# A change to a kernel

A Trainium2 kernel in raw Bass. Each change is traced through the code before it is run; then its result is given, and at the end why.

## The inputs

From the reference program:

~~~python
kernel_name = 'mk_metaformer_d1_conv_nchw256_r4_0c400a'
_drawn_inputs = setup_inputs
def setup_inputs(seed: int=0):
    np.random.seed(seed)
    _w = jnp.asarray
    def _rec_inputs():
        import jax
        import jax.numpy as jnp
        _gk = jax.random.key(seed)
        x = -0.0003957 + 1 * jax.random.normal(jax.random.fold_in(_gk, 1), (16, 64, 56, 56), jnp.float32)
        return x
    x = _rec_inputs()
    def _L0_conv_setup():
        import jax, jax.numpy as jnp
        import numpy as np
        B, C, H, W = (16, 64, 56, 56)
        K = 7
        G = 16
        RR = 4
        CR = C // RR
        EPS = 1e-05
        key = jax.random.key(seed)
        ks = jax.random.split(key, 7)
        s1 = 1.0 / np.sqrt(C)
        s2 = 1.0 / np.sqrt(CR)
        return {'x': jax.random.normal(ks[0], (B, C, H, W), jnp.float32), 'w1': jax.random.uniform(ks[1], (CR, C), jnp.float32, -s1, s1), 'b1': jax.random.uniform(ks[2], (CR,), jnp.float32, -s1, s1), 'gamma': jnp.ones((CR,), jnp.float32), 'beta': jnp.zeros((CR,), jnp.float32), 'w2': jax.random.uniform(ks[3], (K * K * G, CR), jnp.float32, -s2, s2), 'b2': jax.random.uniform(ks[4], (K * K * G,), jnp.float32, -s2, s2)}
    _L0_conv_all = _L0_conv_setup()
    _L0_conv_in = {k: v for k, v in _L0_conv_all.items() if k in ('w1', 'b1', 'gamma', 'beta', 'w2', 'b2')}
    del _L0_conv_all
    def _L0_ffn_setup():
        import jax, jax.numpy as jnp
        import numpy as np
        TOP_K = 2
        key = jax.random.key(seed)
        ks = jax.random.split(key, 4)
        B, L, D, H, E = (8, 1024, 64, 256, 8)
        s = 0.02
        return {'x': jax.random.normal(ks[0], (B, L, D), jnp.float32), 'Wg': jax.random.normal(ks[1], (D, E), jnp.float32) * s, 'bg': jnp.zeros((E,), jnp.float32), 'W1': jax.random.normal(ks[2], (E, D, H), jnp.float32) * s, 'b1': jnp.zeros((E, H), jnp.float32), 'W2': jax.random.normal(ks[3], (E, H, D), jnp.float32) * s, 'b2': jnp.zeros((E, D), jnp.float32)}
    _L0_ffn_all = _L0_ffn_setup()
    _L0_ffn_in = {k: v for k, v in _L0_ffn_all.items() if k in ('Wg', 'bg', 'W1', 'b1', 'W2', 'b2')}
    del _L0_ffn_all
    return {'x': x, 'L0_conv_w1': _L0_conv_in['w1'], 'L0_conv_b1': _L0_conv_in['b1'], 'L0_conv_gamma': _L0_conv_in['gamma'], 'L0_conv_beta': _L0_conv_in['beta'], 'L0_conv_w2': _L0_conv_in['w2'], 'L0_conv_b2': _L0_conv_in['b2'], 'L0_ffn_Wg': _L0_ffn_in['Wg'], 'L0_ffn_bg': _L0_ffn_in['bg'], 'L0_ffn_W1': _L0_ffn_in['W1'], 'L0_ffn_b1': _L0_ffn_in['b1'], 'L0_ffn_W2': _L0_ffn_in['W2'], 'L0_ffn_b2': _L0_ffn_in['b2']}
def setup_inputs(seed=0):
    import zlib
    import numpy as np
    out = dict(_drawn_inputs(seed))
    spreads = {'L0_conv_gamma': (1.0, 0.2),
     'L0_conv_beta': (0.0, 0.1),
     'L0_ffn_bg': (0.0, 0.496),
     'L0_ffn_b1': (0.0, 0.8),
     'L0_ffn_b2': (0.0, 0.368)}
    factors = {'L0_conv_b1': 8.0, 'L0_ffn_Wg': 2.804, 'L0_ffn_W1': 8.0, 'L0_ffn_W2': 7.475}
    for name, (base, spread) in spreads.items():
        noise = np.random.default_rng([zlib.crc32(name.encode()), seed]).standard_normal(out[name].shape)
        drawn = base * np.exp(spread * noise) if base else spread * noise
        out[name] = jnp.asarray(drawn.astype(out[name].dtype))
    for name, factor in factors.items():
        out[name] = (out[name] * factor).astype(out[name].dtype)
    return out
~~~

## The kernel

This version passes the check below. Parts that the changes do not touch are left out, as marked.

~~~python
from contextlib import ExitStack
import concourse.bass as bass
from concourse import mybir
F32 = mybir.dt.float32
F32R = mybir.dt.float32r
ALU = mybir.AluOpType
ACT = mybir.ActivationFunctionType
AX_X = mybir.AxisListType.X
P = 128
B, C, H, W = 16, 64, 56, 56
HW = H * W
K = 7
PAD = K // 2
G = 16
D = C // G
CR = 16
F = CR + 1
E = 8
HID = 256
HB = E * HID // P
EPS_C, EPS_BN, EPS_T = 1e-6, 1e-5, 1e-5
PARITY = 2
P8 = B // PARITY
T = 392
TR = T // W
UNIT = 2 * T
UNITS = HW // UNIT
SUB = 98
NSUB = UNIT // SUB
WP = 64
KR = 16
KP = KR * K
STRIPS = 5
OUT0 = (0, 13, 23, 33, 43)
NOUT = (13, 10, 10, 10, 13)
IN0 = (0, 10, 20, 30, 40)
ROWS = (7, 5, 5, 5, 7)
MROWS = max(ROWS)
MF = MROWS * F
TL = 40
TAP0 = 13
BAND0 = TAP0 - NOUT[0] + 1
BAND_AT = (3, 3, 3, 3, 0)
BN = (3 + 2 * MROWS) * F
SUMS = ((0, 1), (2, 3), (4,))
SUM_AT = (0, 13, 0, 10, 0)
STORES = (((0, 13, 0), (13, 10, 13)), ((23, 20, 0),), ((43, 13, 0),))
STORE_AT = (1, 2, 3)
PICK0 = SUM_AT[1] + NOUT[1] - 1
CH = 4
CN = D * 2 * W
XS_H = C * P8 * WP
XS_SIZE = PARITY * H * XS_H
V_J = TL * F
V_G = K * V_J
V_SIZE = G * V_G
def before(it, k, per, lag):
    return (it, k - lag) if k >= lag else (it - 1, k - lag + per)
def stands(it, k, per, total):
    return not isinstance(it, int) or 0 <= it * per + k < total
def rounds(eng, total, per, tail, step):
    for k in range(per):
        step(0, k)
    with eng.Fori(1, total // per) as it:
        for k in range(per):
            step(it, k)
    for k in range(tail):
        step(total // per, k)
def wait_count(eng, sem, count):
    if not isinstance(count, int) or count > 0:
        eng.wait_ge(sem, count)
def metaformer_block(nc, x, conv_w1, conv_b1, gamma, beta, conv_w2, conv_b2,
                     wg, bg, w1, b1, w2, b2, out):
    xs = nc.dram_tensor("xs", (XS_SIZE + WP,), F32)
    rs = nc.dram_tensor("rs", (H, F, PARITY, P8, W), F32)
    vf = nc.dram_tensor("vf", (V_SIZE,), F32)
    co = nc.dram_tensor("co", (PARITY, C, H, P8, W), F32)
    with ExitStack() as kept:
        ident = kept.enter_context(nc.sbuf_tensor("ident", [P, P], F32))
        affine = kept.enter_context(nc.sbuf_tensor("affine", [MF, 2], F32))
        ident_r = kept.enter_context(nc.sbuf_tensor("ident_r", [P, P], F32R))
        sel = kept.enter_context(nc.sbuf_tensor("sel", [P, E, C], F32R))
# ... lines 83 to 86 left out
def norm_stage(nc, x, conv_w1, conv_b1, gamma, beta, conv_w2, conv_b2, xs, rs, vf, ident, affine,
               ident_r, sel):
    STEPS = P8 * UNITS
    PER = 2 * UNITS
    PAIR_ROWS = H // UNITS
    GROUPS = 2
    with ExitStack() as ctx:
        def sb(name, shape, dt=F32):
            return ctx.enter_context(nc.sbuf_tensor(name, shape, dt))
        def ps(name, shape):
            return ctx.enter_context(nc.psum_tensor(name, shape, F32))
        def sem(name):
            return ctx.enter_context(nc.semaphore(name))
# ... lines 100 to 134 left out
        x_in = [sem(f"x_in{i}") for i in range(2)]
# ... lines 136 to 157 left out
        WEIGHTS = 2 + 8 + 2
        CLEARED = 15
# ... lines 160 to 171 left out
            def step(it, k):
                j, v = before(it, k, PER, 3)
                if v % 2 == 1 and stands(j, v, PER, STEPS):
                    pair = j * 2 + v // UNITS
                    grp = v // 2 % GROUPS
                    sp.wait_ge(rt_done, j * (PER // 2) + v // 2 + 1)
                    for q in range(4):
                        row = (4 * grp + q) * TR
                        for i in range(PARITY):
                            dst = rs[row:row + TR, 0:CR, i, bass.ds(pair, 1), :]
                            sp.dma_start(dst.rearrange("h c u w -> c h (u w)"),
                                         rt[grp][32 * q + CR * i:32 * q + CR * (i + 1), :]
                                         .rearrange("c (h w) -> c h w", h=TR)).then_inc(rs_out[grp], 16)
                if v % UNITS == UNITS - 1 and stands(j, v, PER, STEPS):
                    pair, slot = j * 2 + v // UNITS, v // UNITS
                    sp.wait_ge(normed, j * PER + v + 1)
                    for i in range(PARITY):
                        sp.dma_start(xs_map[i][:, :, bass.ds(pair * WP, WP)],
                                     xpad[slot][C * i:C * (i + 1), :, :]).then_inc(xs_out[slot], 16)
                    if isinstance(j, int) and j * 2 + slot + 2 >= P8:
                        return
                    sp.wait_ge(centered, j * PER + v + 1)
                    sp.dma_start(xin[slot][:, :], x_pairs[bass.ds(pair + 2, 1)]
                                 .rearrange("u p n -> p (u n)")).then_inc(x_in[slot], 16)
# ... lines 196 to 284 left out
            def step(it, k):
                if stands(it, k, PER, STEPS):
                    center_and_square(it, k)
                a = before(it, k, PER, 1)
                if stands(*a, PER, STEPS):
                    deviation(*a)
                a = before(it, k, PER, 3)
                if stands(*a, PER, STEPS):
                    r_tiles(*a)
# ... lines 294 to 348 left out
            def step(it, k):
                if stands(it, k, PER, STEPS):
                    center_unit(it, k)
                a = before(it, k, PER, 1)
                if stands(*a, PER, STEPS):
                    variances(*a)
                a = before(it, k, PER, 3)
                if stands(*a, PER, STEPS):
                    reduce_channels(*a)
                a = before(it, k, PER, 2)
                if stands(*a, PER, STEPS):
                    widen(*a)
# ... lines 361 to 400 left out
            def step(it, k):
                a = before(it, k, PER, 2)
                if stands(*a, PER, STEPS):
                    normalise(*a)
                a = before(it, k, PER, 1)
                if stands(*a, PER, STEPS):
                    reciprocals(*a)
                a = before(it, k, PER, 3)
                if stands(*a, PER, STEPS):
                    statistics(*a)
# ... lines 411 to 438 left out
def conv_stage(nc, xs, rs, vf, co, affine):
    STEPS = G * PARITY
    PER = 2 * PARITY
    XN = D * P8 * WP
    NU = STRIPS * CH
    ZR, XR, PR = 3, 4, 2
    with ExitStack() as ctx:
        def sb(name, shape, dt=F32):
            return ctx.enter_context(nc.sbuf_tensor(name, shape, dt))
        def sem(name):
            return ctx.enter_context(nc.semaphore(name))
        r_all = sb("r_all", [MF, STRIPS, 2, PARITY, P8 * W])
        pick = sb("pick", [MF, PICK0 + 32])
        xq = [sb(f"xq{i}", [KP, XN]) for i in range(XR)]
        xq_hi = [sb(f"xq_hi{i}", [KP, XN], F32R) for i in range(XR)]
        xq_lo = [sb(f"xq_lo{i}", [KP, XN], F32R) for i in range(XR)]
        band = [sb(f"band{i}", [KP, BN]) for i in range(2)]
        band_hi = [sb(f"band_hi{i}", [KP, BN], F32R) for i in range(2)]
        band_lo = [sb(f"band_lo{i}", [KP, BN], F32R) for i in range(2)]
        prod = [sb(f"prod{i}", [MF, CH, 2, CN]) for i in range(PR)]
        ob = [sb(f"ob{i}", [P, CN]) for i in range(2)]
        z_ps = [ctx.enter_context(nc.psum_tensor(f"z_ps{i}", [P, 2, 512], F32)) for i in range(ZR)]
        o_ps = [ctx.enter_context(nc.psum_tensor(f"o_ps{i}", [P, 512], F32)) for i in range(2)]
        r_in = [sem(f"r_in{i}") for i in range(STRIPS)]
        r_ready = sem("r_ready")
        pick_own = sem("pick_own")
        x_in = [sem(f"xq_in{i}") for i in range(XR)]
        band_in = [sem(f"band_in{i}") for i in range(2)]
        x_hi = sem("x_hi")
        x_lo = sem("x_lo")
        b_hi = sem("b_hi")
        b_lo = sem("b_lo")
        z_done = sem("z_done")
        weighted = sem("weighted")
        summed = sem("summed")
        ob_done = sem("ob_done")
        ob_out = [sem(f"ob_out{i}") for i in range(2)]
        block = ctx.enter_context(nc.Block())
        def strip(it, k, r):
            return (it * PER + k) * STRIPS + r
        @block.sync
        def _(sp):
            def load_maps(it, k, r):
                slot = (k * STRIPS + r) % XR
                wait_count(sp, x_lo, strip(it, k, r) - XR + 1)
                top, par = IN0[r], k % PARITY
                rows = xs[0:XS_SIZE].rearrange("(i h g x) -> i h g x", i=PARITY, h=H, g=G)[
                    par, top:top + KR, bass.ds(it * 2 + k // PARITY, 1), :]
                src = bass.AP(rows.tensor, rows.offset, [[XS_H, KR], [1, K], [1, XN]])
                sp.dma_start(xq[slot][:, :], src).then_inc(x_in[slot], 16)
            def load_band(it, k):
                slot = k // PARITY
                wait_count(sp, b_lo, it * 2 + slot - 1)
                rows = vf[0:V_SIZE].rearrange("(g v) -> g v", g=G)[bass.ds(it * 2 + slot, 1), :]
                src = bass.AP(rows.tensor, rows.offset + BAND0 * F, [[F, KR], [V_J, K], [1, BN]])
                sp.dma_start(band[slot][:, :], src).then_inc(band_in[slot], 16)
            def store(it, k, s):
                n = (it * PER + k) * len(SUMS) + s
                slot = (k * len(SUMS) + s) % 2
                sp.wait_ge(ob_done, n + 1)
                for h0, rows, at in STORES[s]:
                    for q in range(CH):
                        dst = co[k % PARITY].rearrange("(g d) h p w -> g h d (p w)", g=G)
                        dst = dst[bass.ds(it * 2 + k // PARITY, 1), h0:h0 + rows, :, 2 * q * W:2 * (q + 1) * W]
                        sp.dma_start(dst.rearrange("u h d w -> h (u d) w"),
                                     ob[slot][32 * q + at:32 * q + at + rows, :]
                                     .rearrange("p (d w) -> p d w", d=D)).then_inc(ob_out[slot], 16)
            def step(it, k):
                own = stands(it, k, PER, STEPS)
                a = before(it, k, PER, 1)
                if own and k % PARITY == 0:
                    load_band(it, k)
                for r in range(STRIPS):
                    if own:
                        load_maps(it, k, r)
                    if isinstance(it, int) and it == 0 and k == 0:
                        for m in range(2):
                            for j in range(ROWS[r]):
                                h = OUT0[r] + max(NOUT[r] - 1 - (m * ROWS[r] + j), 0)
                                sp.dma_start(r_all[F * j:F * j + CR, r, m, :, :],
                                             rs[h, 0:CR].rearrange("f i p w -> f i (p w)")
                                             ).then_inc(r_in[r], 16)
                            sp.dma_start(r_all[CR:F * (ROWS[r] - 1) + F:F, r, m, :, :],
                                         rs[0:ROWS[r], CR].rearrange("f i p w -> f i (p w)")
                                         ).then_inc(r_in[r], 16)
                    if stands(*a, PER, STEPS) and r in STORE_AT:
                        store(*a, STORE_AT.index(r))
            rounds(sp, STEPS, PER, 1, step)
            for i in range(2):
                sp.wait_ge(ob_out[i], sum(len(STORES[n % len(SUMS)]) for n in range(i, STEPS * len(SUMS), 2))
                           * CH * 16)
        @block.gpsimd
        def _(pool):
            pool.memset(pick[:, :], 0.0).then_inc(pick_own, 1)
            for f in range(F):
                cols = pick[:, PICK0 + 1 - MROWS:PICK0 + 1]
                pool.wait_ge(pick_own, f + 1)
                pool.affine_select(out=cols, in_=cols, compare_op=ALU.not_equal, fill=1.0,
                                   base=-(F * (MROWS - 1) + f), pattern=[[F, MROWS]],
                                   channel_multiplier=1).then_inc(pick_own, 1)
            def step(it, k):
                if k % PARITY == 0:
                    slot = k // PARITY
                    pool.wait_ge(b_hi, it * 2 + slot + 1)
                    wait_count(pool, z_done, (it * PER + k - 2) * NU)
                    pool.tensor_tensor(band_lo[slot][:, :], band[slot][:, :],
                                       band_hi[slot][:, :].bitcast(F32), ALU.subtract).then_inc(b_lo, 1)
                for r in range(STRIPS):
                    n, slot = strip(it, k, r), (k * STRIPS + r) % XR
                    pool.wait_ge(x_hi, n + 1)
                    wait_count(pool, z_done, (n - XR + 1) * CH)
                    pool.tensor_tensor(xq_lo[slot][:, :], xq[slot][:, :],
                                       xq_hi[slot][:, :].bitcast(F32), ALU.subtract).then_inc(x_lo, 1)
            rounds(pool, STEPS, PER, 0, step)
        @block.scalar
        def _(act):
            def split_band(it, k):
                slot = k // PARITY
                act.wait_ge(band_in[slot], it * 16 + 16)
                wait_count(act, z_done, (it * PER + k - 2) * NU)
                nc.scalar.activation(band_hi[slot][:, :], band[slot][:, :], ACT.Copy).then_inc(b_hi, 1)
            def split_maps(it, k, r):
                n, slot = strip(it, k, r), (k * STRIPS + r) % XR
                uses = (k * STRIPS + r) // XR
                act.wait_ge(x_in[slot], (it * (PER * STRIPS // XR) + uses + 1) * 16)
                wait_count(act, z_done, (n - XR + 1) * CH)
                nc.scalar.activation(xq_hi[slot][:, :], xq[slot][:, :], ACT.Copy).then_inc(x_hi, 1)
            def evacuate(it, k, s):
                n = (it * PER + k) * len(SUMS) + s
                slot = (k * len(SUMS) + s) % 2
                act.wait_ge(summed, n + 1)
                in_round = sum(len(STORES[i % len(SUMS)]) for i in range(slot, PER * len(SUMS), 2))
                so_far = sum(len(STORES[i % len(SUMS)]) for i in range(slot, k * len(SUMS) + s, 2))
                wait_count(act, ob_out[slot], (it * in_round + so_far) * CH * 16)
                nc.scalar.activation(ob[slot][:, :], o_ps[slot][:, 0:CN], ACT.Copy).then_inc(ob_done, 1)
            def step(it, k):
                own = stands(it, k, PER, STEPS)
                a = before(it, k, PER, 1)
                if own and k % PARITY == 0:
                    split_band(it, k)
                for r in range(STRIPS):
                    if own:
                        split_maps(it, k, r)
                    if isinstance(it, int) and it == 0 and k == 0:
                        act.wait_ge(r_in[r], 2 * (ROWS[r] + 1) * 16)
                        rows = slice(0, F * ROWS[r])
                        nc.scalar.activation(r_all[rows, r, :, :, :], r_all[rows, r, :, :, :], ACT.Relu,
                                             scale=affine[rows, 0:1], bias=affine[rows, 1:2]).then_inc(r_ready, 1)
                    for s in range(len(SUMS)):
                        if r == (SUMS[s][-1] + 2) % STRIPS:
                            b = (it, k) if SUMS[s][-1] + 2 < STRIPS else a
                            if stands(*b, PER, STEPS):
                                evacuate(*b, s)
            rounds(act, STEPS, PER, 1, step)
        @block.tensor
        def _(pe):
            pe.wait_ge(pick_own, F + 1)
            def filters(it, k, r, q):
                n, slot = it * PER + k, (k * STRIPS + r) % XR
                u = r * CH + q
                bank = u % ZR
                last = u - ZR if u >= ZR else max(i for i in range(NU) if i % ZR == bank) - NU
                wait_count(pe, weighted, n * NU + last + 1)
                maps = [part[slot][:, :].rearrange("p (d i w) -> p d i w", d=D, i=P8)[
                    :, :, 2 * q:2 * q + 2, 0:W] for part in (xq_hi, xq_lo)]
                rows = ROWS[r] * F
                for m in range(2):
                    zt = z_ps[bank][0:rows, m, 0:CN]
                    at = BAND_AT[r] * F + m * rows
                    hi, lo = (part[k // PARITY][:, at:at + rows] for part in (band_hi, band_lo))
                    nc.tensor.matmul(zt, hi, maps[0], start=True, stop=False)
                    nc.tensor.matmul(zt, hi, maps[1], start=False, stop=False)
                    mm = nc.tensor.matmul(zt, lo, maps[0], start=False, stop=True)
                mm.then_inc(z_done, 1)
            def sums(it, k, r):
                n = it * PER + k
                s = [r in group for group in SUMS].index(True)
                slot, first, last = (k * len(SUMS) + s) % 2, r == SUMS[s][0], r == SUMS[s][-1]
                pe.wait_ge(weighted, n * NU + (r + 1) * CH)
                if first:
                    wait_count(pe, ob_done, n * len(SUMS) + s - 1)
                rows = ROWS[r] * F
                for m in range(2):
                    bottom = SUM_AT[r] + NOUT[r] - 1 - m * ROWS[r]
                    cols = slice(PICK0 - bottom, PICK0 - bottom + 32)
                    for q in range(CH):
                        mm = nc.tensor.matmul(o_ps[slot][32 * q:32 * (q + 1), 0:CN], pick[0:rows, cols],
                                              prod[(k * STRIPS + r) % PR][0:rows, q, m, :],
                                              start=first and m == 0, stop=last and m == 1)
                if last:
                    mm.then_inc(summed, 1)
            def step(it, k):
                own = stands(it, k, PER, STEPS)
                if own and k % PARITY == 0:
                    pe.wait_ge(b_lo, it * 2 + k // PARITY + 1)
                for r in range(STRIPS):
                    if own:
                        pe.wait_ge(x_lo, strip(it, k, r) + 1)
                        filters(it, k, r, 0)
                        filters(it, k, r, 1)
                    if r > 0 and own:
                        sums(it, k, r - 1)
                    a = before(it, k, PER, 1)
                    if r == 0 and stands(*a, PER, STEPS):
                        sums(*a, STRIPS - 1)
                    if own:
                        filters(it, k, r, 2)
                        filters(it, k, r, 3)
            rounds(pe, STEPS, PER, 1, step)
        @block.vector
        def _(dve):
            def step(it, k):
                for r in range(STRIPS):
                    if isinstance(it, int) and it == 0 and k == 0:
                        dve.wait_ge(r_ready, r + 1)
                    rows = ROWS[r] * F
                    for q in range(CH):
                        u = r * CH + q
                        dve.wait_ge(z_done, (it * PER + k) * NU + u + 1)
                        by = r_all[0:rows, r, :, k % PARITY, 2 * q * W:2 * (q + 1) * W]
                        nc.vector.tensor_tensor(
                            prod[(k * STRIPS + r) % PR][0:rows, q, :, :].rearrange("p m (d x) -> p m d x", d=D),
                            z_ps[u % ZR][0:rows, :, 0:CN].rearrange("p m (d x) -> p m d x", d=D),
                            by.unsqueeze(2).broadcast_to([rows, 2, D, 2 * W]),
                            ALU.mult).then_inc(weighted, 1)
            rounds(dve, STEPS, PER, 0, step)
def moe_stage(nc, x, co, wg, bg, w1, b1, w2, b2, out, ident_r, sel):
    STEPS = B * UNITS
    PER = PARITY * UNITS
    PAIRS = E // 2
    SLOTS = HB
    WEIGHT_SLOTS = (3, 7, 11, 13)
    GATE_OPS = 20
    STACK = P // (2 * E)
    with ExitStack() as ctx:
        def sb(name, shape, dt=F32):
            return ctx.enter_context(nc.sbuf_tensor("moe_" + name, shape, dt))
        def sem(name):
            return ctx.enter_context(nc.semaphore(name))
# ... lines 678 to 703 left out
        first = sb("first", [SUB, NSUB, E])
# ... lines 705 to 721 left out
        h_ps = [ctx.enter_context(nc.psum_tensor(f"h_ps{i}", [P, 2, 512], F32)) for i in range(2)]
        y_ps = ctx.enter_context(nc.psum_tensor("y_ps", [P, 2, 512], F32))
        m_ps = [ctx.enter_context(nc.psum_tensor(f"m_ps{i}", [P, 512], F32)) for i in range(2)]
# ... lines 725 to 747 left out
        FRONT = [("center0", 0), ("center1", 0), ("gates", 4), ("gates_t", 5), ("rstd_t0", 8), ("rstd_t1", 8),
                 ("rstd0", 10), ("rstd1", 10)]
        MID = [("weight_t0", 1), ("weight_t1", 1)] + [(f"weight{p}{t}", s) for p, s in enumerate(WEIGHT_SLOTS) for t in range(2)]
        END = [("result", 9)]
        def misc_uses(front, mid, end):
            uses = FRONT * front + MID * mid + END * end
            return sorted(uses, key=lambda u: u[1])
# ... lines 755 to 778 left out
            def store(step, it, k):
                at, _ = misc(*step, "result")
                sp.wait_ge(misc_out, at + 1)
                img = out.rearrange("(p i) c h w -> p i c (h w)", i=PARITY)
                for t in range(2):
                    at0 = UNIT * (k % UNITS) + T * t
                    sp.dma_start(img[bass.ds(it, 1), k // UNITS, :, at0:at0 + T]
                                 .rearrange("u c t -> (u c) t"),
                                 res[k % 2][C * t:C * (t + 1), :]).then_inc(res_out[k % 2], 16)
            def step(it, k):
                if stands(it, k, PER, STEPS):
                    load(it, k)
                if isinstance(it, int) and it == 0 and k == 0:
                    for half in range(2):
                        rows = slice(C * half, C * (half + 1))
                        sp.dma_start(w1_raw[rows, :].rearrange("c (e n) -> c e n", e=E),
                                     w1.rearrange("e c n -> c e n")).then_inc(weights_in, 16)
                        sp.dma_start(wg_raw[rows, :], wg).then_inc(weights_in, 16)
                    sp.dma_start(w2_s[:, :, :], w2.rearrange("e (b p) d -> p (e b) d", p=P)).then_inc(weights_in, 16)
                    sp.dma_start(b1_s[:, :], b1.rearrange("e (b p) -> p (e b)", p=P),
                                 allow_slow_non_contiguous=True).then_inc(weights_in, 16)
                    sp.dma_start(b2_s[:, :], b2.rearrange("(q e) d -> (e d) q", e=2),
                                 allow_slow_non_contiguous=True).then_inc(weights_in, 16)
                    sp.dma_start(bg_s[:, :], bg.partition_broadcast(SUB)).then_inc(weights_in, 16)
                z = before(it, k, PER, 2)
                if stands(*z, PER, STEPS):
                    store((it, k), *z)
# ... lines 806 to 808 left out
        WEIGHTS = 8 * 16
        FILLS = 6 + E + 8
        @block.gpsimd
        def _(pool):
# ... lines 813 to 825 left out
            for cols, rows, base in ((slice(0, E), [[-1, E]], 0), (slice(E, E + 1), [[0, 1]], -2 * 32)):
                pool.affine_select(out=turn_gate[:, :, cols], in_=turn_gate[:, :, cols],
                                   compare_op=ALU.not_equal, fill=1.0, base=base,
                                   pattern=[[-32, 2]] + rows, channel_multiplier=1).then_inc(fills, 1)
                done += 1
                pool.wait_ge(fills, done)
# ... lines 832 to 884 left out
            def step(it, k):
                f, a = (it, k), before(it, k, PER, 1)
                own, mid = (stands(*i, PER, STEPS) for i in (f, a))
                n = it * PER + k
                for slot in range(SLOTS):
                    if mid:
                        gelu(*a, slot)
                    if own and slot == 11:
                        at, _ = misc(it, k, "rstd1")
                        act.wait_ge(misc_out, at + 1)
                        nc.scalar.activation(tok[k % 2][:, :, :], xn[:, :, :], ACT.Copy).then_inc(tok_hi, 1)
                    if own and slot == 13:
                        act.wait_ge(gate, n * GATE_OPS + 10)
                        nc.scalar.activation(tanh[:, :], gap[:, :], ACT.Tanh, scale=0.5).then_inc(tanh_done, 1)
# ... lines 899 to 929 left out
            def use(it, k, name):
                at, bank = misc(it, k, name)
                wait_count(pe, misc_out, at - 1)
                return m_ps[bank]
# ... lines 934 to 991 left out
            def step(it, k):
                f, a, z = (it, k), before(it, k, PER, 1), before(it, k, PER, 2)
                own, mid, end = (stands(*i, PER, STEPS) for i in (f, a, z))
                for slot in range(SLOTS):
                    p, u = slot // 4, slot % 4
                    if mid:
                        hidden(*a, slot)
                    if p > 0 and mid:
                        outputs(*a, p - 1, u)
                    if p == 0 and end:
                        outputs(*z, PAIRS - 1, u)
                    if own:
                        front(*f, slot)
                    if mid:
                        weights(f, *a, slot)
                    if end and slot == 9:
                        result(f, *z)
# ... lines 1009 to 1022 left out
            def gates(it, k):
                nc.vector.tensor_copy(gate_raw[:, :], filled(it, k, "gates")[:, 0:T]).then_inc(misc_out, 1)
# ... lines 1025 to 1032 left out
            def each(stat):
                return stat[:, :].unsqueeze(2).broadcast_to([SUB, NSUB, E])
# ... lines 1035 to 1153 left out
_INS = ["x", "L0_conv_w1", "L0_conv_b1", "L0_conv_gamma", "L0_conv_beta", "L0_conv_w2", "L0_conv_b2",
        "L0_ffn_Wg", "L0_ffn_bg", "L0_ffn_W1", "L0_ffn_b1", "L0_ffn_W2", "L0_ffn_b2"]
_OUTS = [((B, C, H, W), "float32")]
def kernel(**inputs):
# ... lines 1158 to 1163 left out
    for name in _INS:
        a = _np.ascontiguousarray(inputs[name])
        arrays[f"in_{name}_dram"] = a
        args.append(nc.dram_tensor(f"in_{name}_dram", a.shape, _mybir.dt.from_np(a.dtype), kind="ExternalInput").ap())
    for i, (shape, dtype) in enumerate(_OUTS):
        dt = _mybir.dt.from_np(_np.dtype(dtype))
        args.append(nc.dram_tensor(f"out_{i}_dram", shape, dt, kind="ExternalOutput").ap())
# ... lines 1171 to 1174 left out
~~~

## The check

Each version is built for the chip and then run in the instruction-level simulator with its race detector on. The run must end, and the outputs must be finite and agree with the reference within bounds. A version can fail by a data race, a semaphore race, a deadlock, NaN or inf, wrong values, a read of memory that it has not written, or a refusal by the build. The simulator fills memory that was never written with NaN and refuses most reads of bytes that still belong to an earlier tile.

## Change 1, to the kernel above

~~~diff
--- before.py
+++ after.py
@@ -28,27 +28,29 @@
 SUB = 98
 NSUB = UNIT // SUB
 WP = 64
-KR = 16
-KP = KR * K
-STRIPS = 5
-OUT0 = (0, 13, 23, 33, 43)
-NOUT = (13, 10, 10, 10, 13)
-IN0 = (0, 10, 20, 30, 40)
-ROWS = (7, 5, 5, 5, 7)
-MROWS = max(ROWS)
+MROWS = 7
 MF = MROWS * F
+BLOCKS = H // MROWS
+STRIP_BLOCKS = ((0, 1), (2,), (3,), (4,), (5,), (6, 7))
+IN0 = (0, 11, 18, 25, 32, 39)
+KR = (17, 16, 16, 16, 16, 17)
+STRIPS = len(IN0)
+KP = max(KR) * K
+BAND0 = 1
+TAP0 = BAND0 + 2 * MROWS - 1
 TL = 40
-TAP0 = 13
-BAND0 = TAP0 - NOUT[0] + 1
-BAND_AT = (3, 3, 3, 3, 0)
-BN = (3 + 2 * MROWS) * F
-SUMS = ((0, 1), (2, 3), (4,))
-SUM_AT = (0, 13, 0, 10, 0)
-STORES = (((0, 13, 0), (13, 10, 13)), ((23, 20, 0),), ((43, 13, 0),))
-STORE_AT = (1, 2, 3)
-PICK0 = SUM_AT[1] + NOUT[1] - 1
+BN = (max(IN0[b] - MROWS * m for b, blocks in enumerate(STRIP_BLOCKS) for m in blocks)
+      + TAP0 - BAND0 + PAD + 1) * F
+HALF_BLOCKS = BLOCKS // 2
+HALF_ROWS = H // 2
+PICK0 = HALF_ROWS - 1
 CH = 4
 CN = D * 2 * W
+UNITS_OF = [(r, [(m, q) for m in blocks] if len(blocks) == 2 else [(blocks[0], q), (blocks[0], q + 1)])
+            for r, blocks in enumerate(STRIP_BLOCKS) for q in range(0, CH, 3 - len(blocks))]
+NU = len(UNITS_OF)
+LAST_UNIT = [max(u for u, (s, _) in enumerate(UNITS_OF) if s == r) for r in range(STRIPS)]
+BANK_OF = [u % 3 for u in range(NU - 1)] + [1]
 XS_H = C * P8 * WP
 XS_SIZE = PARITY * H * XS_H
 V_J = TL * F
@@ -440,14 +442,15 @@
     STEPS = G * PARITY
     PER = 2 * PARITY
     XN = D * P8 * WP
-    NU = STRIPS * CH
-    ZR, XR, PR = 3, 4, 2
+    XP = XN * 3 // 4
+    XR, PR = 4, 2
+    HALVES = 2
     with ExitStack() as ctx:
         def sb(name, shape, dt=F32):
             return ctx.enter_context(nc.sbuf_tensor(name, shape, dt))
         def sem(name):
             return ctx.enter_context(nc.semaphore(name))
-        r_all = sb("r_all", [MF, STRIPS, 2, PARITY, P8 * W])
+        r_all = sb("r_all", [MF, BLOCKS, PARITY, P8 * W])
         pick = sb("pick", [MF, PICK0 + 32])
         xq = [sb(f"xq{i}", [KP, XN]) for i in range(XR)]
         xq_hi = [sb(f"xq_hi{i}", [KP, XN], F32R) for i in range(XR)]
@@ -455,78 +458,93 @@
         band = [sb(f"band{i}", [KP, BN]) for i in range(2)]
         band_hi = [sb(f"band_hi{i}", [KP, BN], F32R) for i in range(2)]
         band_lo = [sb(f"band_lo{i}", [KP, BN], F32R) for i in range(2)]
-        prod = [sb(f"prod{i}", [MF, CH, 2, CN]) for i in range(PR)]
-        ob = [sb(f"ob{i}", [P, CN]) for i in range(2)]
-        z_ps = [ctx.enter_context(nc.psum_tensor(f"z_ps{i}", [P, 2, 512], F32)) for i in range(ZR)]
-        o_ps = [ctx.enter_context(nc.psum_tensor(f"o_ps{i}", [P, 512], F32)) for i in range(2)]
-        r_in = [sem(f"r_in{i}") for i in range(STRIPS)]
+        prod = [sb(f"prod{i}", [MF, 2 * CH, CN]) for i in range(PR)]
+        ob = [sb(f"ob{i}", [P, CN]) for i in range(HALVES)]
+        z_ps = [ctx.enter_context(nc.psum_tensor(f"z_ps{i}", [P, 2, 512], F32)) for i in range(3)]
+        o_ps = [ctx.enter_context(nc.psum_tensor(f"o_ps{i}", [P, 512], F32)) for i in range(HALVES)]
+        r_in = [sem(f"r_in{i}") for i in range(2)]
         r_ready = sem("r_ready")
         pick_own = sem("pick_own")
         x_in = [sem(f"xq_in{i}") for i in range(XR)]
+        x_edge = [sem(f"xq_edge{i}") for i in range(2)]
         band_in = [sem(f"band_in{i}") for i in range(2)]
         x_hi = sem("x_hi")
-        x_lo = sem("x_lo")
+        x_lo_pool = sem("x_lo_pool")
+        x_lo_dve = sem("x_lo_dve")
         b_hi = sem("b_hi")
         b_lo = sem("b_lo")
         z_done = sem("z_done")
         weighted = sem("weighted")
         summed = sem("summed")
         ob_done = sem("ob_done")
-        ob_out = [sem(f"ob_out{i}") for i in range(2)]
+        ob_out = [sem(f"ob_out{i}") for i in range(HALVES)]
         block = ctx.enter_context(nc.Block())
         def strip(it, k, r):
             return (it * PER + k) * STRIPS + r
+        def slot_of(k, r):
+            return (k * STRIPS + r) % XR
+        def slot_free(it, k, r):
+            j, v = (it, k) if r >= XR else before(it, k, PER, 1)
+            return (j * PER + v) * NU + LAST_UNIT[(r - XR) % STRIPS] + 1
+        def half_of(r):
+            return STRIP_BLOCKS[r][0] // HALF_BLOCKS
+        R_PARTS = ((0, 2), (2, BLOCKS))
         @block.sync
         def _(sp):
             def load_maps(it, k, r):
-                slot = (k * STRIPS + r) % XR
-                wait_count(sp, x_lo, strip(it, k, r) - XR + 1)
+                slot = slot_of(k, r)
+                wait_count(sp, x_lo_pool, strip(it, k, r) - XR + 1)
+                wait_count(sp, x_lo_dve, strip(it, k, r) - XR + 1)
                 top, par = IN0[r], k % PARITY
                 rows = xs[0:XS_SIZE].rearrange("(i h g x) -> i h g x", i=PARITY, h=H, g=G)[
-                    par, top:top + KR, bass.ds(it * 2 + k // PARITY, 1), :]
-                src = bass.AP(rows.tensor, rows.offset, [[XS_H, KR], [1, K], [1, XN]])
-                sp.dma_start(xq[slot][:, :], src).then_inc(x_in[slot], 16)
+                    par, top:top + KR[r], bass.ds(it * 2 + k // PARITY, 1), :]
+                src = bass.AP(rows.tensor, rows.offset, [[XS_H, 16], [1, K], [1, XN]])
+                sp.dma_start(xq[slot][0:16 * K, :], src).then_inc(x_in[slot], 16)
+                if KR[r] > 16:
+                    src = bass.AP(rows.tensor, rows.offset + 16 * XS_H, [[1, K], [1, XN]])
+                    sp.dma_start(xq[slot][16 * K:17 * K, :], src).then_inc(x_edge[half_of(r)], 16)
             def load_band(it, k):
                 slot = k // PARITY
                 wait_count(sp, b_lo, it * 2 + slot - 1)
                 rows = vf[0:V_SIZE].rearrange("(g v) -> g v", g=G)[bass.ds(it * 2 + slot, 1), :]
-                src = bass.AP(rows.tensor, rows.offset + BAND0 * F, [[F, KR], [V_J, K], [1, BN]])
+                src = bass.AP(rows.tensor, rows.offset + BAND0 * F, [[F, max(KR)], [V_J, K], [1, BN]])
                 sp.dma_start(band[slot][:, :], src).then_inc(band_in[slot], 16)
             def store(it, k, s):
-                n = (it * PER + k) * len(SUMS) + s
-                slot = (k * len(SUMS) + s) % 2
-                sp.wait_ge(ob_done, n + 1)
-                for h0, rows, at in STORES[s]:
-                    for q in range(CH):
-                        dst = co[k % PARITY].rearrange("(g d) h p w -> g h d (p w)", g=G)
-                        dst = dst[bass.ds(it * 2 + k // PARITY, 1), h0:h0 + rows, :, 2 * q * W:2 * (q + 1) * W]
-                        sp.dma_start(dst.rearrange("u h d w -> h (u d) w"),
-                                     ob[slot][32 * q + at:32 * q + at + rows, :]
-                                     .rearrange("p (d w) -> p d w", d=D)).then_inc(ob_out[slot], 16)
+                sp.wait_ge(ob_done, (it * PER + k) * HALVES + s + 1)
+                for q in range(CH):
+                    dst = co[k % PARITY].rearrange("(g d) h p w -> g h d (p w)", g=G)
+                    dst = dst[bass.ds(it * 2 + k // PARITY, 1), HALF_ROWS * s:HALF_ROWS * (s + 1), :,
+                              2 * q * W:2 * (q + 1) * W]
+                    sp.dma_start(dst.rearrange("u h d w -> h (u d) w"),
+                                 ob[s][32 * q:32 * q + HALF_ROWS, :]
+                                 .rearrange("p (d w) -> p d w", d=D)).then_inc(ob_out[s], 16)
+            def load_r(part):
+                first, end = R_PARTS[part]
+                for j in range(MROWS):
+                    top = MROWS * first + MROWS - 1 - j
+                    sp.dma_start(r_all[F * j:F * j + CR, first:end, :, :],
+                                 rs[top:MROWS * end:MROWS, 0:CR].rearrange("b f i p w -> f b i (p w)")
+                                 ).then_inc(r_in[part], 16)
+                sp.dma_start(r_all[CR:MF:F, first:end, :, :],
+                             rs[MROWS * first:MROWS * end, CR].rearrange("(b j) i p w -> j b i (p w)", j=MROWS)
+                             ).then_inc(r_in[part], 16)
             def step(it, k):
                 own = stands(it, k, PER, STEPS)
                 a = before(it, k, PER, 1)
+                start = isinstance(it, int) and it == 0 and k == 0
                 if own and k % PARITY == 0:
                     load_band(it, k)
                 for r in range(STRIPS):
                     if own:
                         load_maps(it, k, r)
-                    if isinstance(it, int) and it == 0 and k == 0:
-                        for m in range(2):
-                            for j in range(ROWS[r]):
-                                h = OUT0[r] + max(NOUT[r] - 1 - (m * ROWS[r] + j), 0)
-                                sp.dma_start(r_all[F * j:F * j + CR, r, m, :, :],
-                                             rs[h, 0:CR].rearrange("f i p w -> f i (p w)")
-                                             ).then_inc(r_in[r], 16)
-                            sp.dma_start(r_all[CR:F * (ROWS[r] - 1) + F:F, r, m, :, :],
-                                         rs[0:ROWS[r], CR].rearrange("f i p w -> f i (p w)")
-                                         ).then_inc(r_in[r], 16)
-                    if stands(*a, PER, STEPS) and r in STORE_AT:
-                        store(*a, STORE_AT.index(r))
+                    if start and r < 2:
+                        load_r(r)
+                if stands(*a, PER, STEPS):
+                    store(*a, 0)
+                    store(*a, 1)
             rounds(sp, STEPS, PER, 1, step)
-            for i in range(2):
-                sp.wait_ge(ob_out[i], sum(len(STORES[n % len(SUMS)]) for n in range(i, STEPS * len(SUMS), 2))
-                           * CH * 16)
+            for i in range(HALVES):
+                sp.wait_ge(ob_out[i], STEPS * CH * 16)
         @block.gpsimd
         def _(pool):
             pool.memset(pick[:, :], 0.0).then_inc(pick_own, 1)
@@ -544,11 +562,11 @@
                     pool.tensor_tensor(band_lo[slot][:, :], band[slot][:, :],
                                        band_hi[slot][:, :].bitcast(F32), ALU.subtract).then_inc(b_lo, 1)
                 for r in range(STRIPS):
-                    n, slot = strip(it, k, r), (k * STRIPS + r) % XR
+                    n, slot, rows = strip(it, k, r), slot_of(k, r), slice(0, KR[r] * K)
                     pool.wait_ge(x_hi, n + 1)
-                    wait_count(pool, z_done, (n - XR + 1) * CH)
-                    pool.tensor_tensor(xq_lo[slot][:, :], xq[slot][:, :],
-                                       xq_hi[slot][:, :].bitcast(F32), ALU.subtract).then_inc(x_lo, 1)
+                    wait_count(pool, z_done, slot_free(it, k, r))
+                    pool.tensor_tensor(xq_lo[slot][rows, 0:XP], xq[slot][rows, 0:XP],
+                                       xq_hi[slot][rows, 0:XP].bitcast(F32), ALU.subtract).then_inc(x_lo_pool, 1)
             rounds(pool, STEPS, PER, 0, step)
         @block.scalar
         def _(act):
@@ -558,110 +576,122 @@
                 wait_count(act, z_done, (it * PER + k - 2) * NU)
                 nc.scalar.activation(band_hi[slot][:, :], band[slot][:, :], ACT.Copy).then_inc(b_hi, 1)
             def split_maps(it, k, r):
-                n, slot = strip(it, k, r), (k * STRIPS + r) % XR
+                slot, rows = slot_of(k, r), slice(0, KR[r] * K)
                 uses = (k * STRIPS + r) // XR
                 act.wait_ge(x_in[slot], (it * (PER * STRIPS // XR) + uses + 1) * 16)
-                wait_count(act, z_done, (n - XR + 1) * CH)
-                nc.scalar.activation(xq_hi[slot][:, :], xq[slot][:, :], ACT.Copy).then_inc(x_hi, 1)
+                if KR[r] > 16:
+                    act.wait_ge(x_edge[half_of(r)], (it * PER + k + 1) * 16)
+                wait_count(act, z_done, slot_free(it, k, r))
+                nc.scalar.activation(xq_hi[slot][rows, :], xq[slot][rows, :], ACT.Copy).then_inc(x_hi, 1)
             def evacuate(it, k, s):
-                n = (it * PER + k) * len(SUMS) + s
-                slot = (k * len(SUMS) + s) % 2
-                act.wait_ge(summed, n + 1)
-                in_round = sum(len(STORES[i % len(SUMS)]) for i in range(slot, PER * len(SUMS), 2))
-                so_far = sum(len(STORES[i % len(SUMS)]) for i in range(slot, k * len(SUMS) + s, 2))
-                wait_count(act, ob_out[slot], (it * in_round + so_far) * CH * 16)
-                nc.scalar.activation(ob[slot][:, :], o_ps[slot][:, 0:CN], ACT.Copy).then_inc(ob_done, 1)
+                n = it * PER + k
+                act.wait_ge(summed, n * HALVES + s + 1)
+                wait_count(act, ob_out[s], n * CH * 16)
+                nc.scalar.activation(ob[s][:, :], o_ps[s][:, 0:CN], ACT.Copy).then_inc(ob_done, 1)
             def step(it, k):
                 own = stands(it, k, PER, STEPS)
                 a = before(it, k, PER, 1)
+                start = isinstance(it, int) and it == 0 and k == 0
                 if own and k % PARITY == 0:
                     split_band(it, k)
                 for r in range(STRIPS):
                     if own:
                         split_maps(it, k, r)
-                    if isinstance(it, int) and it == 0 and k == 0:
-                        act.wait_ge(r_in[r], 2 * (ROWS[r] + 1) * 16)
-                        rows = slice(0, F * ROWS[r])
-                        nc.scalar.activation(r_all[rows, r, :, :, :], r_all[rows, r, :, :, :], ACT.Relu,
-                                             scale=affine[rows, 0:1], bias=affine[rows, 1:2]).then_inc(r_ready, 1)
-                    for s in range(len(SUMS)):
-                        if r == (SUMS[s][-1] + 2) % STRIPS:
-                            b = (it, k) if SUMS[s][-1] + 2 < STRIPS else a
-                            if stands(*b, PER, STEPS):
-                                evacuate(*b, s)
+                    if start and r < 2:
+                        act.wait_ge(r_in[r], (MROWS + 1) * 16)
+                        part = r_all[:, R_PARTS[r][0]:R_PARTS[r][1], :, :]
+                        nc.scalar.activation(part, part, ACT.Relu, scale=affine[:, 0:1],
+                                             bias=affine[:, 1:2]).then_inc(r_ready, 1)
+                    if r in (1, 3) and stands(*a, PER, STEPS):
+                        evacuate(*a, r // 2)
             rounds(act, STEPS, PER, 1, step)
         @block.tensor
         def _(pe):
             pe.wait_ge(pick_own, F + 1)
-            def filters(it, k, r, q):
-                n, slot = it * PER + k, (k * STRIPS + r) % XR
-                u = r * CH + q
-                bank = u % ZR
-                last = u - ZR if u >= ZR else max(i for i in range(NU) if i % ZR == bank) - NU
-                wait_count(pe, weighted, n * NU + last + 1)
-                maps = [part[slot][:, :].rearrange("p (d i w) -> p d i w", d=D, i=P8)[
-                    :, :, 2 * q:2 * q + 2, 0:W] for part in (xq_hi, xq_lo)]
-                rows = ROWS[r] * F
-                for m in range(2):
-                    zt = z_ps[bank][0:rows, m, 0:CN]
-                    at = BAND_AT[r] * F + m * rows
-                    hi, lo = (part[k // PARITY][:, at:at + rows] for part in (band_hi, band_lo))
+            def filters(it, k, u):
+                n = it * PER + k
+                r, parts = UNITS_OF[u]
+                slot, bank = slot_of(k, r), BANK_OF[u]
+                if u == 0 or UNITS_OF[u - 1][0] != r:
+                    pe.wait_ge(x_lo_pool, strip(it, k, r) + 1)
+                    pe.wait_ge(x_lo_dve, strip(it, k, r) + 1)
+                last = [v - NU for v in range(NU) if BANK_OF[v] == bank] + [
+                    v for v in range(u) if BANK_OF[v] == bank]
+                wait_count(pe, weighted, n * NU + last[-1] + 1)
+                rows = slice(0, KR[r] * K)
+                for i, (m, q) in enumerate(parts):
+                    maps = [part[slot][rows, :].rearrange("p (d i w) -> p d i w", d=D, i=P8)[
+                        :, :, 2 * q:2 * q + 2, 0:W] for part in (xq_hi, xq_lo)]
+                    zt = z_ps[bank][0:MF, i, 0:CN]
+                    at = (TAP0 - BAND0 + PAD + IN0[r] - MROWS * m - (MROWS - 1)) * F
+                    hi, lo = (part[k // PARITY][rows, at:at + MF] for part in (band_hi, band_lo))
                     nc.tensor.matmul(zt, hi, maps[0], start=True, stop=False)
                     nc.tensor.matmul(zt, hi, maps[1], start=False, stop=False)
                     mm = nc.tensor.matmul(zt, lo, maps[0], start=False, stop=True)
                 mm.then_inc(z_done, 1)
             def sums(it, k, r):
-                n = it * PER + k
-                s = [r in group for group in SUMS].index(True)
-                slot, first, last = (k * len(SUMS) + s) % 2, r == SUMS[s][0], r == SUMS[s][-1]
-                pe.wait_ge(weighted, n * NU + (r + 1) * CH)
-                if first:
-                    wait_count(pe, ob_done, n * len(SUMS) + s - 1)
-                rows = ROWS[r] * F
-                for m in range(2):
-                    bottom = SUM_AT[r] + NOUT[r] - 1 - m * ROWS[r]
+                n, s = it * PER + k, half_of(r)
+                pe.wait_ge(weighted, n * NU + LAST_UNIT[r] + 1)
+                if STRIP_BLOCKS[r][0] % HALF_BLOCKS == 0:
+                    wait_count(pe, ob_done, (n - 1) * HALVES + s + 1)
+                for i, m in enumerate(STRIP_BLOCKS[r]):
+                    bottom = MROWS * (m % HALF_BLOCKS) + MROWS - 1
                     cols = slice(PICK0 - bottom, PICK0 - bottom + 32)
                     for q in range(CH):
-                        mm = nc.tensor.matmul(o_ps[slot][32 * q:32 * (q + 1), 0:CN], pick[0:rows, cols],
-                                              prod[(k * STRIPS + r) % PR][0:rows, q, m, :],
-                                              start=first and m == 0, stop=last and m == 1)
-                if last:
+                        mm = nc.tensor.matmul(o_ps[s][32 * q:32 * (q + 1), 0:CN], pick[:, cols],
+                                              prod[r % PR][:, q * len(STRIP_BLOCKS[r]) + i, :],
+                                              start=m % HALF_BLOCKS == 0,
+                                              stop=m % HALF_BLOCKS == HALF_BLOCKS - 1)
+                if m % HALF_BLOCKS == HALF_BLOCKS - 1:
                     mm.then_inc(summed, 1)
             def step(it, k):
                 own = stands(it, k, PER, STEPS)
+                a = before(it, k, PER, 1)
                 if own and k % PARITY == 0:
                     pe.wait_ge(b_lo, it * 2 + k // PARITY + 1)
-                for r in range(STRIPS):
+                for u in range(NU):
                     if own:
-                        pe.wait_ge(x_lo, strip(it, k, r) + 1)
-                        filters(it, k, r, 0)
-                        filters(it, k, r, 1)
-                    if r > 0 and own:
-                        sums(it, k, r - 1)
-                    a = before(it, k, PER, 1)
-                    if r == 0 and stands(*a, PER, STEPS):
+                        filters(it, k, u)
+                    if u == 1 and stands(*a, PER, STEPS):
                         sums(*a, STRIPS - 1)
-                    if own:
-                        filters(it, k, r, 2)
-                        filters(it, k, r, 3)
+                    if u - 2 in LAST_UNIT and own:
+                        sums(it, k, LAST_UNIT.index(u - 2))
             rounds(pe, STEPS, PER, 1, step)
         @block.vector
         def _(dve):
+            def low_part(it, k, r):
+                n, slot, rows = strip(it, k, r), slot_of(k, r), slice(0, KR[r] * K)
+                dve.wait_ge(x_hi, n + 1)
+                wait_count(dve, z_done, slot_free(it, k, r))
+                nc.vector.tensor_tensor(xq_lo[slot][rows, XP:XN], xq[slot][rows, XP:XN],
+                                        xq_hi[slot][rows, XP:XN].bitcast(F32), ALU.subtract).then_inc(x_lo_dve, 1)
+            def weigh(it, k, u):
+                r, ((m, q), (m1, _)) = UNITS_OF[u]
+                dve.wait_ge(z_done, (it * PER + k) * NU + u + 1)
+                if m1 != m:
+                    into = prod[r % PR][:, 2 * q:2 * q + 2, :]
+                    by = r_all[:, m:m + 2, k % PARITY, 2 * q * W:2 * (q + 1) * W]
+                else:
+                    into = prod[r % PR][:, q:q + 2, :]
+                    by = r_all[:, m, k % PARITY, 2 * q * W:2 * (q + 2) * W].rearrange("p (m x) -> p m x", m=2)
+                nc.vector.tensor_tensor(into.rearrange("p m (d x) -> p m d x", d=D),
+                                        z_ps[BANK_OF[u]][0:MF, :, 0:CN].rearrange("p m (d x) -> p m d x", d=D),
+                                        by.unsqueeze(2).broadcast_to([MF, 2, D, 2 * W]),
+                                        ALU.mult).then_inc(weighted, 1)
             def step(it, k):
                 for r in range(STRIPS):
-                    if isinstance(it, int) and it == 0 and k == 0:
-                        dve.wait_ge(r_ready, r + 1)
-                    rows = ROWS[r] * F
-                    for q in range(CH):
-                        u = r * CH + q
-                        dve.wait_ge(z_done, (it * PER + k) * NU + u + 1)
-                        by = r_all[0:rows, r, :, k % PARITY, 2 * q * W:2 * (q + 1) * W]
-                        nc.vector.tensor_tensor(
-                            prod[(k * STRIPS + r) % PR][0:rows, q, :, :].rearrange("p m (d x) -> p m d x", d=D),
-                            z_ps[u % ZR][0:rows, :, 0:CN].rearrange("p m (d x) -> p m d x", d=D),
-                            by.unsqueeze(2).broadcast_to([rows, 2, D, 2 * W]),
-                            ALU.mult).then_inc(weighted, 1)
-            rounds(dve, STEPS, PER, 0, step)
+                    if stands(it, k, PER, STEPS):
+                        low_part(it, k, r)
+                    b = (it, k) if r >= 2 else before(it, k, PER, 1)
+                    if not stands(*b, PER, STEPS):
+                        continue
+                    back = (r - 2) % STRIPS
+                    if isinstance(it, int) and it * PER + k == 0:
+                        dve.wait_ge(r_ready, min(back, 1) + 1)
+                    for u in range(NU):
+                        if UNITS_OF[u][0] == back:
+                            weigh(*b, u)
+            rounds(dve, STEPS, PER, 1, step)
 def moe_stage(nc, x, co, wg, bg, w1, b1, w2, b2, out, ident_r, sel):
     STEPS = B * UNITS
     PER = PARITY * UNITS
@@ -823,7 +853,7 @@
                                        channel_multiplier=1).then_inc(fills, 1)
                     done += 1
                     pool.wait_ge(fills, done)
-            for cols, rows, base in ((slice(0, E), [[-1, E]], 0), (slice(E, E + 1), [[0, 1]], -2 * 32)):
+            for cols, rows, base in ((slice(0, E), [[-1, E]], 0), (E, [], -2 * 32)):
                 pool.affine_select(out=turn_gate[:, :, cols], in_=turn_gate[:, :, cols],
                                    compare_op=ALU.not_equal, fill=1.0, base=base,
                                    pattern=[[-32, 2]] + rows, channel_multiplier=1).then_inc(fills, 1)
~~~

### Trace

1. Hunks in order.
   - Constants: seven-row blocks, six strips. `KR` becomes a tuple; `KP`=119; `TAP0` goes 13→14; `PICK0` 22→27. New `UNITS_OF`, `LAST_UNIT`, `BANK_OF`.
   - Conv buffers: `r_all`, `prod`, `ob`, `pick` are reshaped; `x_lo` splits into `x_lo_pool` and `x_lo_dve`; `x_edge` is new; `r_in` shrinks to 2.
   - sync: two-part map load, band load of 17 rows, `load_r`, stores at the end of a step.
   - gpsimd: `xq_lo` columns 0:1536. scalar: row slices, `evacuate` at r=1 and r=3.
   - tensor: unit-based `filters` and `sums`. vector: `low_part` plus delayed `weigh`, tail 1.
   - moe: one `affine_select` column becomes an integer index.

2. Constants. Two-block strips give four units each and one-block strips two: r0 u0–3, r1 4–5, r2 6–7, r3 8–9, r4 10–11, r5 12–15. `NU`=16 and `LAST_UNIT`=[3,5,7,9,11,15]. `BN`=(0+14-1+3+1)·17=289. `at`=(10+IN0−7m)·17: r0 gives 170 and 51, the middle strips 119, r5 119 and 0. The highest end is 170+119=289, which fits.

3. Is the tap alignment right? Band row i, column block j reads tap index 1+i+(10+IN0−7m)+j. Output row h=7m+6−j with input IN0+i needs 14+(IN0+i−h+3)=11+i+IN0−7m+j. The two are equal. Coverage: r0 needs inputs 0..16 (17 rows), r1 11..23 within 11..26, r5 39..55 (17 rows). All are covered.

4. The band read reaches tap 1+16+16=33, below `TL`=40. The last address within a group is 17+272+4080+288=4657, under V_G=4760. The zero fill of `vf` and the use of `TAP0` in the norm stage stand in left-out lines, so they cannot be settled here.

5. Space. `r_all` falls from 35840 to 28672 bytes per partition, `prod` is unchanged at 14336 each, and `pick` gains 20 bytes. PSUM is 3·2+2=8 banks, all used as before.

6. Map loads. The main DMA fills partitions 0:112, the edge DMA 112:119 only when `KR[r] > 16`. `split_maps` then uses `rows` 0:112 or 0:119, so short strips never read unwritten edge rows. Slots are (6k+r)%4; 24 strips per round divide by 4, so the `x_in` value it·6+uses+1 is right. Can `x_edge[0]` be met by a later strip? The next r0 load waits for both low parts through strip 6n+2, after ACT consumed strip 6n's edge. For r5 the wait reaches strip 6n+7, past 6n+5. Both close.

7. Slot reuse. `load_maps` waits for both `x_lo_pool` and `x_lo_dve` at strip−3, so both readers of `xq` have finished; each had waited for `x_hi`, so ACT has too. `slot_free` for r=4 gives z_done n·16+4; for r=0 it gives (n−1)·16+8, the end of r2, four strips earlier. At the first step, r=0..3 give −8, −6, −4, 0 and `wait_count` skips them. ACT's overwrite of `xq_hi` also follows the low parts, because the matmuls that raised `z_done` waited for both.

8. `r_all`. Part 0 takes rs rows 6−j and 13−j; part 1 takes 20−j to 55−j by 7, six rows. The destination shapes [16,2,2,448] and [16,6,2,448] agree. Each part has 7+1 DMAs, matching `(MROWS + 1) * 16`. The ones rows go to partitions 16,33,…,118, seven of them, so all 119 are filled. Who writes `rs[7:56, CR]`? The old code read only `rs[0:ROWS[r], CR]`, rows 0..6; the new one reads all 56. The writer of that column is in left-out lines; nothing printed limits it to seven rows.

9. Filters. For bank reuse, u0 (bank 0) waits for u12 of the previous step, value 16n−3; u1 waits for u15, value 16n; u2 for u14, 16n−1; u15 for u13, 16n+14. The two parts of a unit sit in different banks, so the `start=True` of one does not clear the other. The stationary is [112 or 119, 119] and the moving side has 448 columns, within a bank.

10. `weigh`. Paired blocks write `prod` at 2q, 2q+1 and `sums` reads q·2+i. Single blocks write q, q+1 and `sums` reads q. The multiplier is [119,2,112] in both branches, then broadcast over d. On the first step r=2 waits r_ready 1 (blocks 0, 1), and r=3 waits 2. The tail with it=8 gives b=(7,3) for r=0,1 and weighs r4, r5.

11. Does `weigh` of strip r overwrite `prod[r % 2]` while strip r−2 is being summed? The sums of r0 follow u5, and r2 starts at u6; r1 after u7, r3 at u8; r2 after u9, r4 at u10; r3 after u11, r5 at u12; r4 after u13, next r0 later; r5 after next u1, next r1 at u4. The Trainium skill's TensorE page states that matmuls complete in program order, so `z_done` of a later unit proves the sums have finished.

12. Sums. `pick` puts block j at column 27−j; the slice from 27−bottom gives output row bottom−j, correct from 0 to 27. Half 0 starts at m=0 and stops at m=3; half 1 uses 4..7. The skill's PSUM page ties the clear to bank and quadrant: each q is its own quadrant and each half its own bank, so the starts do not disturb each other. `ob_done` (n−1)·2+s+1 orders the restart after evacuation.

13. Is there a cycle? DVE does low part n before weighing n−2; it needs `z_done` only through n−4, whose bank reuse rests on strips already weighed. ACT's `evacuate(a,1)` at r=3 needs PE's u=1 sums, which need DVE r=1, after low parts r0 and r1, both split by ACT earlier. PE's sums of r0 at u5 need evacuation at ACT r=1; sums of r3 at u11 need r=3, and the split of r3 precedes it. SP's `store(n-1)` follows loads through r5, which need low parts only through r1. ACT's `ob_out` wait n·64 needs stores issued one SP step earlier. No cycle appears.

14. Store: rows 32q..32q+27 go to h 28s..28s+27. The final wait, 32·64, matches four DMAs per step. Low-part operands all start at partition 0, so the two-quadrant DVE hazard is absent. In moe, `turn_gate[:, :, E]` with pattern `[[-32,2]]` selects the same elements as the former size-1 form.

15. Weighing: indices, counts and orders agree throughout the printed lines. The riskiest new access is `rs[7:56, CR]`, whose writer is not printed; among the printed hazards it is the reuse of `prod`, closed by `if u - 2 in LAST_UNIT and own:` with in-order matmuls. A pass is the forecast.

Verdict before the run: it passes the check (chance of passing: 82 in 100).

### Result

The version passed the check.

## Why change 1 passed

A near version was refused by the build:

~~~text
AssertionError: matmul output partition dimension mismatch: expected 0 (lhsT free dimension), but got 119
  line 654, in _: rounds(pe, STEPS, PER, 1, step)
  line 65, in rounds: step(0, k)
  line 649, in step: filters(it, k, u)
  line 623, in filters: nc.tensor.matmul(zt, hi, maps[0], start=True, stop=False)
~~~

From that version to this one (the hunks that bear on the fault; 9 others are left out):

~~~diff
--- before.py
+++ after.py
@@ -41,5 +41,5 @@
 TL = 40
 BN = (max(IN0[b] - MROWS * m for b, blocks in enumerate(STRIP_BLOCKS) for m in blocks)
-      + TAP0 - BAND0 - PAD + MROWS) * F
+      + TAP0 - BAND0 + PAD + 1) * F
 HALF_BLOCKS = BLOCKS // 2
 HALF_ROWS = H // 2
@@ -619,5 +624,5 @@
                         :, :, 2 * q:2 * q + 2, 0:W] for part in (xq_hi, xq_lo)]
                     zt = z_ps[bank][0:MF, i, 0:CN]
-                    at = (TAP0 - BAND0 - PAD + IN0[r] - MROWS * m - (MROWS - 1)) * F
+                    at = (TAP0 - BAND0 + PAD + IN0[r] - MROWS * m - (MROWS - 1)) * F
                     hi, lo = (part[k // PARITY][rows, at:at + MF] for part in (band_hi, band_lo))
                     nc.tensor.matmul(zt, hi, maps[0], start=True, stop=False)
~~~

The easiest place to break was the band offset. The passing line is `at = (TAP0 - BAND0 + PAD + IN0[r] - MROWS * m - (MROWS - 1)) * F`, with `TAP0 - BAND0` = 13 and `PAD` = 3. It gives (10 + IN0 − 7m)·17: 170 and 51 for strip 0, 119 for the middle strips, 119 and 0 for strip 5. With 119 columns the ends reach at most 289, equal to `BN`, and no start is below 0.

The near version had `- PAD`, so the offset was (4 + IN0 − 7m)·17. In unit 0, part m = 0 started at 68, but m = 1 started at −51. On 289 columns the slice −51:68 runs from 238 to 68 and is empty. That is the message's lhsT free dimension of 0 against an output of 119 partitions. The rule, that lhsT's free size must equal the output's partitions, comes from the message. `BN` is 289 under both formulas, so its rewrite did not matter here. The plus sign also aligns the tap: 1 + i + 10 + IN0 − 7m + j is 14 + (IN0 + i − h + 3) for h = 7m + 6 − j.

The reuse of `prod`, slots and banks closes as traced. The chip was not run.

The trace in hindsight. The forecast was right. Steps 2 and 3 decided it: the offsets run from 0 to 170, the highest end is 289, and the tap index matches the output row. Step 15 instead named the `prod` reuse as the riskiest printed hazard; that hazard does close by matmul order, but the near run broke at the band slice. One detail is false: step 1 lists `ob` among the reshaped buffers, but both versions allocate two `[P, CN]` tiles for it; the forecast does not rest on that. Step 4 (the writer of `vf`) and step 8 (the writer of `rs[7:56, CR]`) rested on left-out lines; the simulator pass settles that those reads were of written data with acceptable values there, and nothing about the chip.

To carry over. When strip or tile geometry is rewritten, compute every stationary slice's start as well as its end for the first, middle and last strip: a wrong sign on a padding term can make a start negative and the slice empty.
